# A change to a kernel

A Trainium2 kernel in raw Bass. Each change is traced through the code before it is run; then its result is given, and at the end why.

## The inputs

The reference program's inputs, by name, type and shape:

~~~text
x: float32 [4, 512, 512]
ctx_2048: float32 [4, 64, 512]
mask_BxS2_ik0: int32 [4, 64]
g_xattn: float32 [1]
g_ffn: float32 [1]
L0_xattn_Wq: float32 [512, 512]
L0_xattn_bq: float32 [512]
L0_xattn_Wk: float32 [512, 512]
L0_xattn_bk: float32 [512]
L0_xattn_Wv: float32 [512, 512]
L0_xattn_bv: float32 [512]
L0_xattn_Wo: float32 [512, 512]
L0_xattn_bo: float32 [512]
L0_xattn_ln_gamma: float32 [512]
L0_xattn_ln_beta: float32 [512]
L0_xattn_residual_scale: float32 []
L0_ffn_gate_weight: float32 [8, 512]
L0_ffn_gate_up_proj: float32 [8, 2048, 512]
L0_ffn_down_proj: float32 [8, 512, 1024]
~~~

## The kernel

This version passes the check below. Parts that the changes do not touch are left out, as marked.

~~~python
import concourse.bass as bass
from concourse import mybir
from contextlib import ExitStack
ALU = mybir.AluOpType
ACT = mybir.ActivationFunctionType
AX = mybir.AxisListType
F32 = mybir.dt.float32
F32R = mybir.dt.float32r
I32 = mybir.dt.int32
F16 = mybir.dt.float16
P = 128
H = 512
KC = H // P
NB = 4
S = 512
TT = S // P
NT = NB * TT
TOK = NB * S
T = 64
CT = (NB + 1) * T
NH, HD = 16, 32
PAIRS = NH // 2
E = 8
I = 1024
TOPK = 2
GU = 4
DH = 2
PW = 4 * 512
IC = I // P
MAXT = TOK * TOPK // P + E - 1
V_ORDER = (3, 0, 1, 2)
SLOTT = MAXT + 3
EPS = 1e-5
INV_SCALE = float(HD) ** -0.5
CLIP = 50.0 / INV_SCALE
NEG_BIG = -3.0e38
HW = H + E
def flamingo_gated_block(nc, x, ctx_t, mask, w_attn, b_cols, b_rows, gates, gate_t, w_exp, out):
    st = ExitStack()
    with st:
        def sb(name, shape, dt=F32, scope=st):
            return scope.enter_context(nc.sbuf_tensor(name, shape, dt))
        def sem(name):
            return st.enter_context(nc.semaphore(name))
        bank = [st.enter_context(nc.psum_tensor(f"bank{i}", [P, 512], F32)) for i in range(8)]
        h_dram = nc.dram_tensor("h_rows", [TOK + P, HW], F32).ap()
# ... lines 47 to 71 left out
        pa = ExitStack()
        o_un = sb("o_un", [P, KC, S], F32, pa)
        sc = sb("sc", [P, 2, S], F32, pa)
# ... lines 75 to 86 left out
        q_hi = sb("q_hi", [P, KC, S], F32R, pa)
        q_lo = sb("q_lo", [P, KC, S], F32R, pa)
# ... lines 89 to 97 left out
        v_all = sb("v_all", [P, NB + 1, H], F32, pa)
        kbd_hi = sb("kbd_hi", [P, KC, P], F32R, pa)
        kbd_lo = sb("kbd_lo", [P, KC, P], F32R, pa)
        vbd_hi = sb("vbd_hi", [P, KC, 2, 4, HD], F32R, pa)
        vbd_lo = sb("vbd_lo", [P, KC, 2, 4, HD], F32R, pa)
        hsel = sb("hsel", [P, P + NH], F32R, pa)
        bsel = sb("bsel", [NH, KC, 4, HD], F32R, pa)
        den = sb("den", [NH, S], F32, pa)
        rden = sb("rden", [NH, S], F32, pa)
        r_hi = sb("r_hi", [NH, S], F32R, pa)
        r_lo = sb("r_lo", [NH, S], F32R, pa)
        xs = sb("xs", [P, TT, H], F32, pa)
        hs = sb("hs", [P, TT, H], F32, pa)
        rows = sb("rows", [P, 4, H], F32, pa)
        o_n = sb("o_n", [P, 2, S], F32, pa)
        bcol = sb("bcol", [P, 2, KC], F32, pa)
        lim = sb("lim", [P, NB], F32, pa)
# ... lines 115 to 132 left out
        raw = sb("raw", [P, GU + DH, PW], F32, pe_)
# ... lines 134 to 173 left out
        base = sb("base", [P, E], F32, pr)
# ... lines 175 to 183 left out
        def f32(ap):
            return ap.bitcast(F32)
        wload = [sem(f"attn_weights{w}_loaded") for w in range(4)]
        cload, xload, rload, crload, setup = (sem(n) for n in
            ("constants_loaded", "x_loaded", "residual_loaded", "context_loaded", "pool_setup"))
# ... lines 189 to 196 left out
        q_mm, q_h, q_l = sem("q_product"), sem("q_hi_done"), sem("q_lo_done")
        s_mm, s_clip, s_exp, e_h, e_l = (sem(n) for n in
            ("scores_product", "scores_clipped", "exp_done", "exp_hi_done", "exp_lo_done"))
        pair_mm, o_ev, den_c, den_r, r_h, r_l, r_mm, o_nd, o_h, o_l = (sem(n) for n in
            ("pair_product", "context_copied", "sums_copied", "sums_inverted", "inverse_hi", "inverse_lo",
             "inverse_spread", "context_normalised", "o_hi_done", "o_lo_done"))
# ... lines 203 to 220 left out
        def product3(eng, psum, a_hi, a_lo, b_hi, b_lo, n=KC, first=True, last=True):
            for k in range(n):
                for j, (a, b) in enumerate(((a_hi, b_hi), (a_hi, b_lo), (a_lo, b_hi))):
                    mm = eng.matmul(psum, a(k), b(k), start=(first and k == 0 and j == 0),
                                    stop=(last and k == n - 1 and j == 2))
            return mm
        weight_halves = ((wk_hi[:, :, :], wk_lo[:, :, :]), (wv_hi[:, :, :], wv_lo[:, :, :]),
                         (w_hi[:, 0, :, :], w_lo[:, 0, :, :]), (w_hi[:, 1, :, :], w_lo[:, 1, :, :]))
        def h_bank(t, tail):
            return bank[t % 2 + (4 if tail and t >= 2 else 0)]
        def v_heads(n, q, g):
            v = v_all[g * T:g * T + T, bass.ds(n + 1 - g, 1), :].rearrange("p o (m a d) -> p (o m) a d", m=KC, a=4)
            return v[:, :, 2 * q + g, :]
        def plain(eng):
            eng.wait_ge(wload[0], 16)
        @block.sync
        def _(sp):
            sp.sem_inc(x1_store, 16 * TT)
            sp.sem_inc(h_store, 16 * TT)
            sp.dma_start(c_raw[:, :, :], ctx_t).then_inc(crload, 16)
            for w in range(2):
                sp.dma_start(raw[:, w, :], w_attn[w]).then_inc(wload[w], 16)
            sp.dma_start(xs[:, :, :], x_b[0]).then_inc(xload, 16)
            for w in range(2, 4):
                sp.dma_start(raw[:, w, :], w_attn[w]).then_inc(wload[w], 16)
            sp.wait_ge(w_lo_done, 4)
            def stores(n):
                for t in range(TT):
                    sp.wait_ge(x1_done, n * TT + t + 1)
                    sp.dma_start(out_rows[n * TT + t], xr[:, t, :]).then_inc(x1_store, 16)
                    sp.wait_ge(h_done, n * TT + t + 1)
                    sp.dma_start(h_rows[n * TT + t], dh[:, t, :]).then_inc(h_store, 16)
            def batch(b, back, front):
                if front:
                    sp.wait_ge(hs_done, b * TT + TT)
                    sp.dma_start(xs[:, :, :], x_b[b + 1]).then_inc(xload, 16)
                if back:
                    stores(b - 1)
                sp.wait_ge(x1_store, (b + 1) * 16 * TT)
                sp.dma_start(xr[:, :, :], x_b[b]).then_inc(rload, 16)
            batch(0, False, True)
            with sp.Fori(1, NB - 1) as b:
                batch(b, True, True)
            batch(NB - 1, True, False)
            sp.wait_ge(o_nd, NT)
            sp.wait_ge(e_l, NB * PAIRS)
            for p in range(2):
                sp.dma_start(raw[:, p, :], w_exp[0, p]).then_inc(raw_in[p], 16)
            sp.wait_ge(d_mm, NT)
            for p in range(2, GU):
                sp.dma_start(raw[:, p, :], w_exp[0, p]).then_inc(raw_in[p], 16)
            stores(NB - 1)
            sp.wait_ge(x1_store, 16 * (NT + TT))
            sp.wait_ge(h_store, 16 * (NT + TT))
            sp.wait_ge(lg_done, TT + NT)
            for p in range(GU, GU + DH):
                sp.dma_start(raw[:, p, :], w_exp[0, p]).then_inc(raw_in[p], 16)
            sp.wait_ge(cw_ready, 1)
            sp.dma_start(h_cw, cw[:, :, :]).then_inc(cw_store, 16)
            sp.wait_ge(gath, 16)
            with sp.Fori(1, E) as e:
                for p in range(GU):
                    sp.wait_ge(gu_split, (e - 1) * GU + p + 1)
                    sp.dma_start(raw[:, p, :], w_exp[e, p]).then_inc(raw_in[p], 16)
                for p in range(DH):
                    sp.wait_ge(dn_split, (e - 1) * DH + p + 1)
                    sp.dma_start(raw[:, GU + p, :], w_exp[e, GU + p]).then_inc(raw_in[GU + p], 16)
        @block.vector
        def _(dve):
# ... lines 290 to 292 left out
            dve.wait_ge(c_h, 1)
            dve.tensor_tensor(c_lo[:, :, :], c_raw[:, :, :], f32(c_hi[:, :, :]), ALU.subtract).then_inc(c_l, 1)
            def split_weight(w):
                hi, lo = (a.rearrange("p k n -> p (k n)") for a in weight_halves[w])
                dve.wait_ge(w_hi_done, w + 1)
                dve.tensor_tensor(lo, raw[:, w, :], f32(hi), ALU.subtract).then_inc(w_lo_done, 1)
            def ln_statistics(n, tiles=range(TT)):
                for t in tiles:
                    if t == 0:
                        dve.wait_ge(xload, (n + 1) * 16)
                    bn = dve.bn_stats(st_a[:, t, :], xs[:, t, :])
                if TT - 1 not in tiles:
                    return
                bn.then_inc(ln_stats, 1)
                plain(dve)
                dve.wait_ge(ln_stats, n + 1)
                for t in range(TT):
                    bn = dve.bn_aggr(mv_a[:, t, :], st_a[:, t, :])
                bn.then_inc(ln_mean, 1)
                dve.wait_ge(ln_mean, n + 1)
                dve.tensor_scalar(mn_a[:, :], mv_a[:, :, 0], -1.0, None, ALU.mult)
                dve.tensor_scalar(ve_a[:, :], mv_a[:, :, 1], EPS, None, ALU.add).then_inc(ln_var, 1)
            def x_low(n, k):
                dve.wait_ge(xt_h, n * KC + k + 1)
                dve.tensor_tensor(xt_lo[:, k, :], bank[k % 2][:, :], f32(xt_hi[:, k, :]),
                                  ALU.subtract).then_inc(xt_l, 1)
            def q_low(n, m):
                dve.wait_ge(q_h, n * KC + m + 1)
                dve.scalar_tensor_tensor(out=q_lo[:, m, :], in0=bank[2 + m % 2][:, :], scalar=bcol[:, 0, m:m + 1],
                                         in1=f32(q_hi[:, m, :]), op0=ALU.add, op1=ALU.subtract).then_inc(q_l, 1)
            def k_low(n):
                for g in range(4):
                    r = slice(g * HD, g * HD + HD)
                    c = slice((g % 2) * T, (g % 2) * T + T)
                    dve.wait_ge(k_h, n * 4 + g + 1)
                    dve.tensor_tensor(kbd_lo[r, :, c], k_all[r, :, bass.ds(n * T, T)], f32(kbd_hi[r, :, c]),
                                      ALU.subtract).then_inc(k_l, 1)
            def v_low(n):
                for i in range(4):
                    q, g = i // 2, i % 2
                    r = slice(g * T, g * T + T)
                    dve.wait_ge(v_h, n * 4 + i + 1)
                    dve.tensor_tensor(vbd_lo[r, :, q, 2 * q + g, :], v_heads(n, q, g),
                                      f32(vbd_hi[r, :, q, 2 * q + g, :]), ALU.subtract).then_inc(v_l, 1)
            def invert_sums(n):
                dve.wait_ge(den_c, n + 1)
                dve.reciprocal(rden[:, :], den[:, :]).then_inc(den_r, 1)
                dve.wait_ge(den_r, n + 1)
                dve.tensor_scalar(r_hi[:, :], rden[:, :], 1.0, None, ALU.mult).then_inc(r_h, 1)
                dve.wait_ge(r_h, n + 1)
                dve.tensor_tensor(r_lo[:, :], rden[:, :], f32(r_hi[:, :]), ALU.subtract).then_inc(r_l, 1)
            def normalise(n, m):
                dve.wait_ge(r_mm, n * KC + m + 1)
                dve.wait_ge(o_ev, n * KC + m + 1)
                if m >= 2:
                    dve.wait_ge(o_l, n * KC + m - 1)
                dve.tensor_tensor(o_n[:, m % 2, :], bank[m % 2][:, :], o_un[:, m, :], ALU.mult).then_inc(o_nd, 1)
            def update_and_residual(n, u, r):
                if r is not None:
# ... lines 352 to 354 left out
                    dve.scalar_tensor_tensor(out=xr[:, r, :], in0=dh[:, r, :], scalar=rs[:, r:r + 1],
                                             in1=xr[:, r, :], op0=ALU.mult, op1=ALU.add).then_inc(x1_done, 1)
                    dve.wait_ge(x1_done, n * TT + r + 1)
                    dve.bn_stats(st6h[:, r, :], xr[:, r, :]).then_inc(hstats, 1)
                if u is not None:
                    dve.wait_ge(h_store, (n + 1) * 16 * TT)
                    dve.wait_ge(d_mm, n * TT + u + 1)
                    dve.scalar_tensor_tensor(out=dh[:, u, :], in0=bank[2 + u % 2][:, :], scalar=tg[:, 2:3],
                                             in1=rows[:, 1, :], op0=ALU.mult, op1=ALU.add).then_inc(d_ready, 1)
                if r is not None:
                    plain(dve)
# ... lines 366 to 370 left out
                if r is not None:
                    dve.wait_ge(hmean, n * TT + r + 1)
                    dve.tensor_scalar(veh[:, r:r + 1], mvh[:, r, 1:2], EPS, None, ALU.add).then_inc(hvar, 1)
                if u is not None:
                    plain(dve)
                    dve.wait_ge(dstats, n * TT + u + 1)
                    dve.bn_aggr(mv[:, u, :], st6[:, u, :]).then_inc(dmean, 1)
                    dve.wait_ge(dmean, n * TT + u + 1)
                    dve.tensor_scalar(ve[:, u:u + 1], mv[:, u, 1:2], EPS, None, ALU.add).then_inc(dvar, 1)
                    dve.scalar_tensor_tensor(out=dh[:, u, :], in0=dh[:, u, :], scalar=mv[:, u, 0:1],
                                             in1=rows[:, 2, :], op0=ALU.subtract, op1=ALU.mult).then_inc(dgam, 1)
            def normalised(n, t):
                dve.wait_ge(hrstd, n * TT + t + 1)
                dve.tensor_scalar(dh[:, t, :], xr[:, t, :], mvh[:, t, 0:1], rsh[:, t:t + 1],
                                  ALU.subtract, ALU.mult).then_inc(h_done, 1)
            def keep_logits(n, t, tail=False):
                dve.wait_ge(lg_mm, n * TT + t + 1)
                dve.tensor_copy(logits_t[:, bass.ds((n * TT + t) * P, P)],
                                h_bank(t, tail)[0:E, 0:P]).then_inc(lg_done, 1)
            def batch(b, back, front):
                for s in range(PAIRS + 1):
                    if s < PAIRS:
                        dve.wait_ge(s_mm, b * PAIRS + s + 1)
                        if s >= 2 or back:
                            dve.wait_ge(s_exp, b * PAIRS + s - 1)
                        dve.tensor_scalar(sc[:, s % 2, :], bank[4 + s % 2][:, :], lim[:, bass.ds(b, 1)], -CLIP,
                                          ALU.min, ALU.max).then_inc(s_clip, 1)
                    if s == 0:
                        if back:
                            normalise(b - 1, 0)
                            normalise(b - 1, 1)
                        q_low(b, 2)
                        if back:
                            v_low(b)
                            normalise(b - 1, 2)
                            normalise(b - 1, 3)
                        q_low(b, 3)
                    if s in (1, 2) and front:
                        ln_statistics(b + 1, range(2 * s - 2, 2 * s))
                    if 4 <= s < 8 and back:
                        normalised(b - 1, s - 4)
                    if s == 4 and front:
                        x_low(b + 1, 0)
                        x_low(b + 1, 1)
                    if 2 <= s < 7 and back:
                        update_and_residual(b - 1, s - 2 if s < 6 else None, s - 3 if s > 2 else None)
                    if s == 4 and front:
                        x_low(b + 1, 2)
                        x_low(b + 1, 3)
                    if s in (6, 7) and front:
                        q_low(b + 1, s - 6)
                    if s >= 6 and back:
                        keep_logits(b - 1, s - 6)
                if front:
                    k_low(b + 1)
                if back:
                    keep_logits(b - 1, 3)
                invert_sums(b)
# ... lines 429 to 432 left out
            dve.tensor_scalar(tg[:, 2:3], gsc[:, 2:3], 0.0, 0.3, ALU.max, ALU.min).then_inc(dset, 1)
            dve.tensor_scalar(lim[:, :], mask_sb[:, :], 0.5, 2.0 * CLIP, ALU.is_gt, ALU.mult).then_inc(dset, 1)
            dve.wait_ge(dset, 2)
            dve.wait_ge(gates_ready, 1)
            dve.tensor_scalar(lim[:, :], lim[:, :], -CLIP, None, ALU.add).then_inc(dset, 1)
            dve.tensor_scalar(rows[:, 1, :], rows[:, 1, :], tg[:, 2:3], None, ALU.mult).then_inc(dset, 1)
            dve.tensor_scalar(rows[:, 2:4, :], rows[:, 2:4, :], tg[:, 0:1], None, ALU.mult).then_inc(dset, 1)
            dve.wait_ge(dset, 5)
            dve.wait_ge(kv_mm, 1)
# ... lines 442 to 445 left out
            def v_bias(i, places):
                dve.wait_ge(kv_mm, i + 2)
                for place in places:
                    dve.tensor_tensor(v_all[:, place, :], bank[2 + (place - 1) % NB][:, :], rows[:, 0, :],
                                      ALU.add).then_inc(kv_sb, 1)
# ... lines 451 to 481 left out
            def split_lo(dst, hi, p, done):
                dve.tensor_tensor(dst.rearrange("p k n -> p (k n)"), raw[:, p, :],
                                  f32(hi.rearrange("p k n -> p (k n)")), ALU.subtract).then_inc(done, 1)
            def first_gu(p):
                dve.wait_ge(gu_hi, p + 1)
                split_lo(g_lo[:, p, :, :], g_hi[:, p, :, :], p, gu_split)
            step = [0]
            def link(ins):
                step[0] += 1
                ins.then_inc(rt, 1)
                dve.wait_ge(rt, step[0])
            def bc(ap):
                return ap.to_broadcast(NE3)
# ... lines 495 to 497 left out
            def choose(c, lg, m):
                link(dve.tensor_reduce(m[:, :, 0], lg, AX.X, ALU.max))
                link(dve.tensor_tensor(eq[:, :, :], lg, bc(m[:, :, :]), ALU.is_equal))
                link(dve.scalar_tensor_tensor(out=tmp3[:, :, :], in0=eq[:, :, :], scalar=-float(E),
                                              in1=iota_e[:, :, :], op0=ALU.mult, op1=ALU.add))
                link(dve.tensor_reduce(i1[:, :, 0], tmp3[:, :, :], AX.X, ALU.min))
                link(dve.tensor_tensor(oh[:, c, :, :], iota_e2[:, :, :], bc(i1[:, :, :]), ALU.is_equal))
# ... lines 505 to 569 left out
            dve.tensor_tensor(gt_lo[:, :, :].rearrange("p k n -> p (k n)"), bank[6][:, :],
                              f32(gt_hi[:, :, :].rearrange("p k n -> p (k n)")), ALU.subtract).then_inc(gt_l, 1)
            first_gu(1)
            first_gu(2)
            first_gu(3)
            used = dve.value_load(n_tiles[0:1, 0:1], min_val=1, max_val=MAXT)
            with dve.Fori(0, used) as g:
# ... lines 577 to 579 left out
                def hidden_lo(p):
                    dve.wait_ge(hd_h, g * GU + p + 1)
                    dve.tensor_tensor(hd_lo[:, 2 * p:2 * p + 2, :].rearrange("p k n -> p (k n)"),
                                      bank[4 + p % 2][:, 0:256],
                                      f32(hd_hi[:, 2 * p:2 * p + 2, :].rearrange("p k n -> p (k n)")),
                                      ALU.subtract).then_inc(hd_l, 1)
                def next_lo(p):
                    dve.wait_ge(gu_hi, expert * GU + GU + p + 1)
                    split_lo(g_lo[:, p, :, :], g_hi[:, p, :, :], p, gu_split)
                def down_lo(p):
                    dve.wait_ge(dn_h, expert * DH + p + 1)
                    split_lo(dn_lo[:, p, :, :], dn_hi[:, p, :, :], GU + p, dn_split)
                with dve.If(first):
                    down_lo(0)
                for p in range(GU):
                    dve.wait_ge(silu_done, g * GU + p + 1)
                    dve.tensor_tensor(hid[:, p, :], silu[:, p, :], bank[p][:, 256:512], ALU.mult).then_inc(hid_done, 1)
                    if p >= 2:
                        hidden_lo(p - 2)
# ... lines 599 to 607 left out
                dve.tensor_tensor(gt_lo[:, :, :].rearrange("p k n -> p (k n)"), bank[6][:, :],
                                  f32(gt_hi[:, :, :].rearrange("p k n -> p (k n)")), ALU.subtract).then_inc(gt_l, 1)
                with dve.If(last):
                    next_lo(2)
                    next_lo(3)
        @block.gpsimd
        def _(pool):
            pool.memset(ident[:, :], 0.0).then_inc(setup, 1)
            pool.wait_ge(setup, 1)
            pool.affine_select(out=ident[:, :], in_=ident[:, :], compare_op=ALU.not_equal, fill=1.0,
                               base=0, pattern=[[-1, P]], channel_multiplier=1).then_inc(setup, 1)
            pool.memset(mhalf[:, :], -0.5).then_inc(setup, 1)
            for tile in (kbd_hi, kbd_lo, vbd_hi, vbd_lo, hsel):
                pool.memset(f32(tile[:]), 0.0).then_inc(setup, 1)
            pool.memset(rden[:, :], 1.0).then_inc(setup, 1)
            pool.wait_ge(setup, 9)
            for g in range(2):
                pool.memset(f32(hsel[g * T:g * T + T, NH - 2 + g:NH - 1 + g]), 1.0).then_inc(setup, 1)
            pool.affine_select(out=bsel[:, :, :, :], in_=rden[:, :].rearrange("p (m a d) -> p m a d", m=KC, a=4),
                               compare_op=ALU.is_equal,
                               fill=0.0, base=0, pattern=[[-4, KC], [-1, 4], [0, HD]],
                               channel_multiplier=1).then_inc(setup, 1)
            pool.dma_start(out_rows[NT], f32(kbd_hi[:, :, :]).rearrange("p k n -> p (k n)")).then_inc(pad_store, 16)
            pool.dma_start(h_rows[NT], f32(kbd_hi[:, :, :]).rearrange("p k n -> p (k n)")).then_inc(pad_store, 16)
            pool.dma_start(pad_cw, f32(kbd_hi[:, 0, 0:E])).then_inc(pad_store, 16)
            def ln_inverse(n):
                pool.wait_ge(ln_var, n + 1)
                pool.tensor_tensor(rs_a[:, :], ve_a[:, :], mhalf[:, :], ALU.pow).then_inc(ln_rstd, 1)
                pool.wait_ge(ln_rstd, n + 1)
                pool.tensor_tensor(nm_a[:, :], mn_a[:, :], rs_a[:, :], ALU.mult).then_inc(ln_bias, 1)
            def o_low(n, m):
                pool.wait_ge(o_h, n * KC + m + 1)
                pool.tensor_tensor(o_lo[:, m, :], o_n[:, m % 2, :], f32(o_hi[:, m, :]), ALU.subtract).then_inc(o_l, 1)
            def add_beta(n, t):
                pool.wait_ge(rload, (n + 1) * 16)
                pool.tensor_tensor(xr[:, t, :], xr[:, t, :], rows[:, 3, :], ALU.add).then_inc(xb_done, 1)
            def inverse_delta(n, t):
                pool.wait_ge(dvar, n * TT + t + 1)
                pool.tensor_tensor(rs[:, t:t + 1], ve[:, t:t + 1], mhalf[:, 0:1], ALU.pow).then_inc(drstd, 1)
            def inverse_h(n, t):
                pool.wait_ge(hvar, n * TT + t + 1)
                pool.tensor_tensor(rsh[:, t:t + 1], veh[:, t:t + 1], mhalf[:, 0:1], ALU.pow).then_inc(hrstd, 1)
            def batch(b, back, front):
                for s in range(PAIRS + 1):
                    if s < PAIRS:
                        pool.wait_ge(e_h, b * PAIRS + s + 1)
                        pool.tensor_tensor(ex_lo[:, s % 2, :], ex[:, s % 2, :], f32(ex_hi[:, s % 2, :]),
                                           ALU.subtract).then_inc(e_l, 1)
                    if s == 0 and back:
                        for m in range(KC):
                            o_low(b - 1, m)
                    if s == 2 and front:
                        ln_inverse(b + 1)
                    if 2 <= s < 6 and back:
                        inverse_delta(b - 1, s - 2)
                    if 3 <= s < 7 and back:
                        inverse_h(b - 1, s - 3)
                    if 1 <= s < 5 and back:
                        add_beta(b - 1, s - 1)
            pool.wait_ge(setup, 12)
            ln_inverse(0)
            def pattern(ap, pat, base_, cm):
                pool.iota(ap, pattern=pat, base=base_, channel_multiplier=cm,
                          allow_small_or_imprecise_dtypes=True).then_inc(rt_pool, 1)
            pattern(iota_e[:, :, :], [[0, NT], [1, E]], -E, 0)
            pattern(iota_e2[:, :, :], [[0, NT], [1, E]], -2 * E, 0)
# ... lines 674 to 682 left out
            pool.affine_select(out=upper[:, :], in_=upper[:, :], compare_op=ALU.is_gt, fill=0.0,
                               base=0, pattern=[[1, P]], channel_multiplier=-1).then_inc(rt_pool, 1)
            pool.affine_select(out=tri[:, :, :], in_=tri[:, :, :], compare_op=ALU.is_ge, fill=0.0,
                               base=0, pattern=[[1, E], [-1, E]], channel_multiplier=0).then_inc(rt_pool, 1)
            pool.wait_ge(dset, 5)
            batch(0, False, True)
# ... lines 689 to 699 left out
            for c in range(TOPK):
                pool.tensor_tensor(tok_tile[:, c, :, :], oh_tile[:, c, :, :],
                                   tok1[:, :].unsqueeze(2).to_broadcast([P, NT, SLOTT]), ALU.mult).then_inc(rt_pool, 1)
            pool.wait_ge(slots, 1)
            pool.wait_ge(h_store, 16 * (NT + TT))
            pool.wait_ge(cw_store, 16)
            pool.wait_ge(pad_store, 48)
            def gather():
                pool.indirect_dma_start(out=xg[:, 0:HW], out_offset=None, in_=h_dram[:, :],
                                        in_offset=bass.IndirectOffsetOnAxis(ap=g_idx[:, 0:1], axis=0)
                                        ).then_inc(gath, 16)
# ... lines 711 to 745 left out
        def _(act):
# ... lines 747 to 754 left out
            def split_weight(w):
                act.wait_ge(wload[w], 16)
                hi = weight_halves[w][0].rearrange("p k n -> p (k n)")
                act.activation(hi, raw[:, w, :], ACT.Copy).then_inc(w_hi_done, 1)
            def normalise_x(n, tiles=range(TT)):
                act.wait_ge(ln_bias, n + 1)
                for t in tiles:
                    act.activation(hs[:, t, :], xs[:, t, :], ACT.Identity, scale=rs_a[:, t:t + 1],
                                   bias=nm_a[:, t:t + 1]).then_inc(hs_done, 1)
            def x_high(n, chunks=range(KC)):
                for k in chunks:
                    act.wait_ge(xt_tr, n * KC + k + 1)
                    act.activation(xt_hi[:, k, :], bank[k % 2][:, :], ACT.Copy).then_inc(xt_h, 1)
            def q_high(n, m):
                act.wait_ge(q_mm, n * KC + m + 1)
                act.activation(q_hi[:, m, :], bank[2 + m % 2][:, :], ACT.Identity,
                               bias=bcol[:, 0, m:m + 1]).then_inc(q_h, 1)
            def k_high(n):
                for g in range(4):
                    r = slice(g * HD, g * HD + HD)
                    act.activation(kbd_hi[r, :, (g % 2) * T:(g % 2) * T + T], k_all[r, :, bass.ds(n * T, T)],
                                   ACT.Copy).then_inc(k_h, 1)
            def v_high(n):
                for i in range(4):
                    q, g = i // 2, i % 2
                    act.activation(vbd_hi[g * T:g * T + T, :, q, 2 * q + g, :], v_heads(n, q, g),
                                   ACT.Copy).then_inc(v_h, 1)
            def o_high(n, m):
                act.wait_ge(o_nd, n * KC + m + 1)
                act.activation(o_hi[:, m, :], o_n[:, m % 2, :], ACT.Copy).then_inc(o_h, 1)
            def h_copy(n, t, tail=False):
                act.wait_ge(h_tr, n * TT + t + 1)
                if tail and t >= 2:
                    act.wait_ge(lg_mm, n * TT + t - 1)
                act.activation(ht[:, t % 2, :, :].rearrange("p k n -> p (k n)"), h_bank(t, tail)[:, :],
                               ACT.Copy).then_inc(h_ev, 1)
            def batch(b, back, front):
                for s in range(PAIRS + 1):
                    if s == 0:
                        q_high(b, 2)
                    if s < PAIRS:
                        act.wait_ge(s_clip, b * PAIRS + s + 1)
                        if s >= 2 or back:
                            act.wait_ge(e_l, b * PAIRS + s - 1)
                        act.activation(ex[:, s % 2, :], sc[:, s % 2, :], ACT.Exp, scale=INV_SCALE).then_inc(s_exp, 1)
                        act.wait_ge(s_exp, b * PAIRS + s + 1)
                        if s >= 2 or back:
                            act.wait_ge(pair_mm, b * PAIRS + s - 1)
                        act.activation(ex_hi[:, s % 2, :], ex[:, s % 2, :], ACT.Copy).then_inc(e_h, 1)
                    if s == 0:
                        if back:
                            o_high(b - 1, 0)
                            o_high(b - 1, 1)
                        q_high(b, 3)
                        if back:
                            o_high(b - 1, 2)
                            o_high(b - 1, 3)
                    if s == 3 and front:
                        normalise_x(b + 1)
                    if s == 4 and front:
                        x_high(b + 1)
                    if s in (6, 7) and front:
                        q_high(b + 1, s - 6)
                    if s == PAIRS and front:
                        act.wait_ge(s_mm, b * PAIRS + PAIRS)
                        k_high(b + 1)
                    if s >= 5 and back:
                        h_copy(b - 1, s - 5)
                    if s >= 2 and s % 2 == 0:
                        act.wait_ge(pair_mm, b * PAIRS + s)
                        if s == PAIRS:
                            act.activation(den[:, :], bank[7][0:NH, :], ACT.Copy, scale=1.0 + 1e-8).then_inc(den_c, 1)
                        act.activation(o_un[:, s // 2 - 1, :], bank[6][:, :], ACT.Copy).then_inc(o_ev, 1)
                    if s == PAIRS and front:
                        v_high(b + 1)
            split_weight(0)
            split_weight(1)
            act.wait_ge(cload, 80)
            act.activation(tg[:, 0:2], gsc[:, 0:2], ACT.Tanh).then_inc(gates_ready, 1)
            normalise_x(0)
            x_high(0, range(0, 2))
            split_weight(2)
            x_high(0, range(2, KC))
            act.wait_ge(setup, 12)
            act.wait_ge(pad_store, 48)
            act.wait_ge(kv_sb, 5)
            k_high(0)
            v_high(0)
            q_high(0, 0)
            q_high(0, 1)
# ... lines 845 to 851 left out
            def split_hi(dst, p, done):
                act.activation(dst.rearrange("p k n -> p (k n)"), raw[:, p, :], ACT.Copy).then_inc(done, 1)
            def first_gu(p):
                act.wait_ge(raw_in[p], 16)
                split_hi(g_hi[:, p, :, :], p, gu_hi)
# ... lines 857 to 879 left out
                def hidden_hi(p):
                    act.wait_ge(hd_tr, g * GU + p + 1)
                    act.activation(hd_hi[:, 2 * p:2 * p + 2, :].rearrange("p k n -> p (k n)"),
                                   bank[4 + p % 2][:, 0:256], ACT.Copy).then_inc(hd_h, 1)
                def next_hi(p):
                    act.wait_ge(raw_in[p], expert * 16 + 32)
                    split_hi(g_hi[:, p, :, :], p, gu_hi)
                def down_hi(p):
                    act.wait_ge(raw_in[GU + p], expert * 16 + 16)
                    split_hi(dn_hi[:, p, :, :], GU + p, dn_h)
# ... lines 890 to 914 left out
                act.wait_ge(y_ready, g + 2)
                act.wait_ge(w_next, g + 2)
                act.activation(w_cur[:, :], w_nxt[:, :], ACT.Copy).then_inc(w_moved, 1)
        @block.tensor
        def _(pe):
            pe.sem_inc(y_ready, 1)
            pe.wait_ge(setup, 12)
            def x_transposes(n, chunks=range(KC)):
                pe.wait_ge(hs_done, n * TT + TT)
                for k in chunks:
                    if k >= 2:
                        pe.wait_ge(xt_l, n * KC + k - 1)
                    for t in range(TT):
                        tr = pe.transpose(bank[k % 2][:, t * P:(t + 1) * P], hs[:, t, k * P:(k + 1) * P], ident[:, :])
                    tr.then_inc(xt_tr, 1)
            def q_product(n, m):
                if m == 0:
                    pe.wait_ge(xt_l, n * KC + KC)
                product3(pe, bank[2 + m % 2][:, :],
                         lambda k: w_hi[:, 0, k, m * P:(m + 1) * P], lambda k: w_lo[:, 0, k, m * P:(m + 1) * P],
                         lambda k: xt_hi[:, k, :], lambda k: xt_lo[:, k, :]).then_inc(q_mm, 1)
            def scores(b, s):
                m, r = s // 2, slice((s % 2) * 64, (s % 2) * 64 + 64)
                pe.wait_ge(q_l, b * KC + m + 1)
                if s == 0:
                    pe.wait_ge(k_l, b * 4 + 4)
                if s >= 2:
                    pe.wait_ge(s_clip, b * PAIRS + s - 1)
                product3(pe, bank[4 + s % 2][:, :], lambda k: kbd_hi[r, m, :], lambda k: kbd_lo[r, m, :],
                         lambda k: q_hi[r, m, :], lambda k: q_lo[r, m, :], n=1).then_inc(s_mm, 1)
            def pv(b, s, back):
                m, j = s // 2, s % 2
                pe.wait_ge(e_l, b * PAIRS + s + 1)
                if s == 0:
                    pe.wait_ge(v_l, b * 4 + 4)
                if j == 0 and (m >= 1 or back):
                    pe.wait_ge(o_ev, b * KC + m)
                if s == 0 and back:
                    pe.wait_ge(den_c, b)
                product3(pe, bank[6][:, :],
                         lambda k: vbd_hi[:, m, j, :, :].rearrange("p a d -> p (a d)"),
                         lambda k: vbd_lo[:, m, j, :, :].rearrange("p a d -> p (a d)"),
                         lambda k: ex_hi[:, j, :], lambda k: ex_lo[:, j, :], n=1, first=(j == 0), last=(j == 1))
                at = NH - 2 - 2 * s
                for a, e_ in enumerate((ex_hi, ex_lo)):
                    mm = pe.matmul(bank[7][:, :], hsel[:, at:at + P], e_[:, j, :],
                                   start=(s == 0 and a == 0), stop=(s == PAIRS - 1 and a == 1))
                mm.then_inc(pair_mm, 1)
            def spread(n, m):
                if m == 0:
                    pe.wait_ge(r_l, n + 1)
                    pe.wait_ge(lg_done, n * TT + TT)
                if m >= 2:
                    pe.wait_ge(o_nd, n * KC + m - 1)
                for a, r_ in enumerate((r_hi, r_lo)):
                    mm = pe.matmul(bank[m % 2][:, :], bsel[:, m, :, :].rearrange("p a d -> p (a d)"), r_[:, :],
                                   start=(a == 0), stop=(a == 1))
                mm.then_inc(r_mm, 1)
            def o_product(n, t):
                if t >= 2:
                    pe.wait_ge(d_ready, n * TT + t - 1)
                for k in range(KC):
                    if t == 0:
                        pe.wait_ge(o_l, n * KC + k + 1)
                    mm = product3(pe, bank[2 + t % 2][:, :],
                                  lambda _: o_hi[:, k, t * P:(t + 1) * P], lambda _: o_lo[:, k, t * P:(t + 1) * P],
                                  lambda _: w_hi[:, 1, k, :], lambda _: w_lo[:, 1, k, :],
                                  n=1, first=(k == 0), last=(k == KC - 1))
                mm.then_inc(d_mm, 1)
            def h_transposes(n, t, tail=False):
                pe.wait_ge(h_done, n * TT + t + 1)
                if t >= 2 and not tail:
                    pe.wait_ge(lg_done, n * TT + TT + t - 1)
                for k in range(KC):
                    tr = pe.transpose(h_bank(t, tail)[:, k * P:(k + 1) * P], dh[:, t, k * P:(k + 1) * P], ident[:, :])
                tr.then_inc(h_tr, 1)
            def logits_by_token(tiles):
                for t in tiles:
                    pe.wait_ge(lg_done, TT + t + 1)
                    tr = pe.transpose(bank[3][:, t * E:(t + 1) * E], logits_t[:, t * P:(t + 1) * P], ident[0:E, 0:E])
                return tr
            def router(n, t, tail=False):
                pe.wait_ge(h_ev, n * TT + t + 1)
                for k in range(KC):
                    mm = pe.matmul(h_bank(t, tail)[0:E, 0:P], gate_w[:, k, :], ht[:, t % 2, k, :],
                                   start=(k == 0), stop=(k == KC - 1))
                mm.then_inc(lg_mm, 1)
            def batch(b, back, front):
                for s in range(PAIRS + 1):
                    if s < PAIRS:
                        scores(b, s)
                    if s == 0:
                        pe.wait_ge(q_l, b * KC + 1)
                        q_product(b, 2)
                        if back:
                            spread(b - 1, 0)
                            spread(b - 1, 1)
                        pe.wait_ge(q_l, b * KC + 2)
                        q_product(b, 3)
                        if back:
                            spread(b - 1, 2)
                            spread(b - 1, 3)
                    if s == 4:
                        pv(b, s - 1, back)
                    if s == 4 and front:
                        x_transposes(b + 1, range(0, 2))
                    if 2 <= s < 6 and back:
                        if s == 2:
                            pe.wait_ge(q_l, b * KC + 3)
                        if s == 3:
                            pe.wait_ge(q_l, b * KC + 4)
                        o_product(b - 1, s - 2)
                    if s == 4 and front:
                        x_transposes(b + 1, range(2, KC))
                    if s in (6, 7) and front:
                        if back:
                            pe.wait_ge(d_ready, b * TT + s - 7)
                        q_product(b + 1, s - 6)
                    if s >= 6 and back:
                        router(b - 1, s - 6)
                    if s in (5, 6) and back:
                        if front:
                            pe.wait_ge(xt_l, b * KC + KC + s - 2)
                        else:
                            pe.wait_ge(lg_done, b * TT)
                    if s >= 5 and back:
                        h_transposes(b - 1, s - 5)
                    if s >= 1 and s != 4:
                        pv(b, s - 1, back)
                if back:
                    router(b - 1, 3)
            pe.wait_ge(c_l, 1)
            pe.wait_ge(w_lo_done, 1)
            for m in range(KC):
                mm = product3(pe, bank[6 + m // 2][:, (m % 2) * NB * T:(m % 2 + 1) * NB * T],
                              lambda k: wk_hi[:, k, m * P:(m + 1) * P], lambda k: wk_lo[:, k, m * P:(m + 1) * P],
                              lambda k: c_hi[:, k, 0:NB * T], lambda k: c_lo[:, k, 0:NB * T])
            mm.then_inc(kv_mm, 1)
            pe.wait_ge(w_lo_done, 2)
            for i, n in enumerate(V_ORDER):
                two = slice(n * T, n * T + 2 * T)
                product3(pe, bank[2 + n][:, :], lambda k: c_hi[:, k, two], lambda k: c_lo[:, k, two],
                         lambda k: wv_hi[:, k, :], lambda k: wv_lo[:, k, :]).then_inc(kv_mm, 1)
                if i < 2:
                    x_transposes(0, range(2 * i, 2 * i + 2))
# ... lines 1060 to 1086 left out
            for s in range(1, NT + 1):
                mm = pe.matmul(bank[0][:, s * E:width], ones[:, :], selv[:, 0:width - s * E],
                               start=False, stop=(s == NT), skip_group_check=True)
            mm.then_inc(rt_pe, 1)
            for c in range(TOPK):
                pe.wait_ge(rt_pool, 13 + c)
# ... lines 1093 to 1098 left out
            def slot_rows(n):
                pe.wait_ge(gath, n * 16 + 16)
                for k in range(KC):
                    tr = pe.transpose(bank[6][:, k * P:(k + 1) * P], xg[:, k * P:(k + 1) * P], ident[:, :])
                tr.then_inc(gt_tr, 1)
# ... lines 1104 to 1107 left out
                def hidden_t(p):
                    pe.wait_ge(hid_done, g * GU + p + 1)
                    pe.wait_ge(hd_l, g * GU + p + 1)
                    for c in range(2):
                        tr = pe.transpose(bank[4 + p % 2][:, c * P:(c + 1) * P], hid[:, p, c * P:(c + 1) * P], ident[:, :])
                    tr.then_inc(hd_tr, 1)
                def down(c):
                    if c % 2 == 0:
                        pe.wait_ge(hd_l, g * GU + c // 2 + 3)
                    if c % 4 == 0:
                        pe.wait_ge(dn_split, expert * DH + c // 4 + 1)
                    if c == 0:
                        pe.wait_ge(y_ready, g + 1)
                    mm = product3(pe, bank[7][:, :], lambda k: hd_hi[:, c, :], lambda k: hd_lo[:, c, :],
                                  lambda k: dn_hi[:, c // 4, c % 4, :], lambda k: dn_lo[:, c // 4, c % 4, :],
                                  n=1, first=(c == 0), last=(c == IC - 1))
                    if c == IC - 1:
                        mm.then_inc(y_mm, 1)
# ... lines 1126 to 1142 left out
def kernel(x, ctx_2048, mask_BxS2_ik0, g_xattn, g_ffn, L0_xattn_Wq, L0_xattn_bq, L0_xattn_Wk, L0_xattn_bk,
# ... lines 1144 to 1148 left out
    def c(a):
        return np.ascontiguousarray(np.asarray(a))
    def by_rows(w):
        return np.asarray(w).T.reshape(-1, P, w.shape[0]).transpose(1, 0, 2)
    mask = np.tile(np.asarray(mask_BxS2_ik0).T, (2, 1))
# ... lines 1154 to 1166 left out
    for name, a in ins.items():
        arrays[f"in_{name}"] = c(a)
        aps[name] = nc.dram_tensor(f"in_{name}", a.shape, mybir.dt.from_np(a.dtype), kind="ExternalInput").ap()
    out = nc.dram_tensor("out_rows", [TOK + P, H], F32, kind="ExternalOutput").ap()
# ... lines 1171 to 1174 left out
~~~

## The check

Each version is built for the chip and then run in the instruction-level simulator with its race detector on. The run must end, and the outputs must be finite and agree with the reference within bounds. A version can fail by a data race, a semaphore race, a deadlock, NaN or inf, wrong values, a read of memory that it has not written, or a refusal by the build. The simulator fills memory that was never written with NaN and refuses most reads of bytes that still belong to an earlier tile. The race detector takes semaphore waits and drains, with what follows from them, as order. Queue order serves between TensorE's matmuls and transposes, except in the row-tile case below; on another engine it does not order a compute instruction's write after an earlier compute instruction's read, whatever the distance. It also counts as data races, when nothing orders them, two engines on one PSUM bank and 32-partition quadrant, reads included; two matmuls from different row tiles of one tiling mode into one bank and quadrant; and two Pool instructions in which different Q7 cores both read or both write the same 16 partitions, the cores being counted from each operand's start partition. A wait on an engine's compute instruction covers its earlier compute instructions. Most reads of SBUF or PSUM bytes last written under another tensor's name are refused, padding included.

## Change 1, to the kernel above

~~~diff
--- before.py
+++ after.py
@@ -35,6 +35,7 @@
 CLIP = 50.0 / INV_SCALE
 NEG_BIG = -3.0e38
 HW = H + E
+LO_ROW = 32
 def flamingo_gated_block(nc, x, ctx_t, mask, w_attn, b_cols, b_rows, gates, gate_t, w_exp, out):
     st = ExitStack()
     with st:
@@ -101,11 +102,10 @@
         vbd_hi = sb("vbd_hi", [P, KC, 2, 4, HD], F32R, pa)
         vbd_lo = sb("vbd_lo", [P, KC, 2, 4, HD], F32R, pa)
         hsel = sb("hsel", [P, P + NH], F32R, pa)
-        bsel = sb("bsel", [NH, KC, 4, HD], F32R, pa)
+        bsel = sb("bsel", [P, KC, 4, HD], F32R, pa)
         den = sb("den", [NH, S], F32, pa)
-        rden = sb("rden", [NH, S], F32, pa)
-        r_hi = sb("r_hi", [NH, S], F32R, pa)
-        r_lo = sb("r_lo", [NH, S], F32R, pa)
+        rden = sb("rden", [LO_ROW + NH, S], F32, pa)
+        r_two = sb("r_two", [P, S], F32R, pa)
         xs = sb("xs", [P, TT, H], F32, pa)
         hs = sb("hs", [P, TT, H], F32, pa)
         rows = sb("rows", [P, 4, H], F32, pa)
@@ -336,11 +336,12 @@
                                       f32(vbd_hi[r, :, q, 2 * q + g, :]), ALU.subtract).then_inc(v_l, 1)
             def invert_sums(n):
                 dve.wait_ge(den_c, n + 1)
-                dve.reciprocal(rden[:, :], den[:, :]).then_inc(den_r, 1)
+                dve.reciprocal(rden[0:NH, :], den[:, :]).then_inc(den_r, 1)
                 dve.wait_ge(den_r, n + 1)
-                dve.tensor_scalar(r_hi[:, :], rden[:, :], 1.0, None, ALU.mult).then_inc(r_h, 1)
+                dve.tensor_scalar(r_two[0:NH, :], rden[0:NH, :], 1.0, None, ALU.mult).then_inc(r_h, 1)
                 dve.wait_ge(r_h, n + 1)
-                dve.tensor_tensor(r_lo[:, :], rden[:, :], f32(r_hi[:, :]), ALU.subtract).then_inc(r_l, 1)
+                dve.tensor_tensor(r_two[LO_ROW:LO_ROW + NH, :], rden[0:NH, :], f32(r_two[0:NH, :]),
+                                  ALU.subtract).then_inc(r_l, 1)
             def normalise(n, m):
                 dve.wait_ge(r_mm, n * KC + m + 1)
                 dve.wait_ge(o_ev, n * KC + m + 1)
@@ -396,15 +397,13 @@
                         dve.tensor_scalar(sc[:, s % 2, :], bank[4 + s % 2][:, :], lim[:, bass.ds(b, 1)], -CLIP,
                                           ALU.min, ALU.max).then_inc(s_clip, 1)
                     if s == 0:
-                        if back:
-                            normalise(b - 1, 0)
-                            normalise(b - 1, 1)
                         q_low(b, 2)
                         if back:
                             v_low(b)
-                            normalise(b - 1, 2)
-                            normalise(b - 1, 3)
                         q_low(b, 3)
+                    if s < 2 and back:
+                        normalise(b - 1, 2 * s)
+                        normalise(b - 1, 2 * s + 1)
                     if s in (1, 2) and front:
                         ln_statistics(b + 1, range(2 * s - 2, 2 * s))
                     if 4 <= s < 8 and back:
@@ -617,16 +616,19 @@
             pool.affine_select(out=ident[:, :], in_=ident[:, :], compare_op=ALU.not_equal, fill=1.0,
                                base=0, pattern=[[-1, P]], channel_multiplier=1).then_inc(setup, 1)
             pool.memset(mhalf[:, :], -0.5).then_inc(setup, 1)
-            for tile in (kbd_hi, kbd_lo, vbd_hi, vbd_lo, hsel):
+            for tile in (kbd_hi, kbd_lo, vbd_hi, vbd_lo, hsel, bsel, r_two):
                 pool.memset(f32(tile[:]), 0.0).then_inc(setup, 1)
             pool.memset(rden[:, :], 1.0).then_inc(setup, 1)
-            pool.wait_ge(setup, 9)
+            pool.wait_ge(setup, 11)
             for g in range(2):
                 pool.memset(f32(hsel[g * T:g * T + T, NH - 2 + g:NH - 1 + g]), 1.0).then_inc(setup, 1)
-            pool.affine_select(out=bsel[:, :, :, :], in_=rden[:, :].rearrange("p (m a d) -> p m a d", m=KC, a=4),
-                               compare_op=ALU.is_equal,
-                               fill=0.0, base=0, pattern=[[-4, KC], [-1, 4], [0, HD]],
-                               channel_multiplier=1).then_inc(setup, 1)
+            for i, row in enumerate((0, LO_ROW)):
+                pool.wait_ge(setup, 13 + i)
+                pool.affine_select(out=bsel[row:row + NH, :, :, :],
+                                   in_=rden[row:row + NH, :].rearrange("p (m a d) -> p m a d", m=KC, a=4),
+                                   compare_op=ALU.is_equal,
+                                   fill=0.0, base=0, pattern=[[-4, KC], [-1, 4], [0, HD]],
+                                   channel_multiplier=1).then_inc(setup, 1)
             pool.dma_start(out_rows[NT], f32(kbd_hi[:, :, :]).rearrange("p k n -> p (k n)")).then_inc(pad_store, 16)
             pool.dma_start(h_rows[NT], f32(kbd_hi[:, :, :]).rearrange("p k n -> p (k n)")).then_inc(pad_store, 16)
             pool.dma_start(pad_cw, f32(kbd_hi[:, 0, 0:E])).then_inc(pad_store, 16)
@@ -653,9 +655,9 @@
                         pool.wait_ge(e_h, b * PAIRS + s + 1)
                         pool.tensor_tensor(ex_lo[:, s % 2, :], ex[:, s % 2, :], f32(ex_hi[:, s % 2, :]),
                                            ALU.subtract).then_inc(e_l, 1)
-                    if s == 0 and back:
-                        for m in range(KC):
-                            o_low(b - 1, m)
+                    if s < 2 and back:
+                        o_low(b - 1, 2 * s)
+                        o_low(b - 1, 2 * s + 1)
                     if s == 2 and front:
                         ln_inverse(b + 1)
                     if 2 <= s < 6 and back:
@@ -664,7 +666,7 @@
                         inverse_h(b - 1, s - 3)
                     if 1 <= s < 5 and back:
                         add_beta(b - 1, s - 1)
-            pool.wait_ge(setup, 12)
+            pool.wait_ge(setup, 15)
             ln_inverse(0)
             def pattern(ap, pat, base_, cm):
                 pool.iota(ap, pattern=pat, base=base_, channel_multiplier=cm,
@@ -802,13 +804,10 @@
                             act.wait_ge(pair_mm, b * PAIRS + s - 1)
                         act.activation(ex_hi[:, s % 2, :], ex[:, s % 2, :], ACT.Copy).then_inc(e_h, 1)
                     if s == 0:
-                        if back:
-                            o_high(b - 1, 0)
-                            o_high(b - 1, 1)
                         q_high(b, 3)
-                        if back:
-                            o_high(b - 1, 2)
-                            o_high(b - 1, 3)
+                    if s < 2 and back:
+                        o_high(b - 1, 2 * s)
+                        o_high(b - 1, 2 * s + 1)
                     if s == 3 and front:
                         normalise_x(b + 1)
                     if s == 4 and front:
@@ -835,7 +834,7 @@
             x_high(0, range(0, 2))
             split_weight(2)
             x_high(0, range(2, KC))
-            act.wait_ge(setup, 12)
+            act.wait_ge(setup, 15)
             act.wait_ge(pad_store, 48)
             act.wait_ge(kv_sb, 5)
             k_high(0)
@@ -918,7 +917,7 @@
         @block.tensor
         def _(pe):
             pe.sem_inc(y_ready, 1)
-            pe.wait_ge(setup, 12)
+            pe.wait_ge(setup, 15)
             def x_transposes(n, chunks=range(KC)):
                 pe.wait_ge(hs_done, n * TT + TT)
                 for k in chunks:
@@ -933,15 +932,18 @@
                 product3(pe, bank[2 + m % 2][:, :],
                          lambda k: w_hi[:, 0, k, m * P:(m + 1) * P], lambda k: w_lo[:, 0, k, m * P:(m + 1) * P],
                          lambda k: xt_hi[:, k, :], lambda k: xt_lo[:, k, :]).then_inc(q_mm, 1)
-            def scores(b, s):
-                m, r = s // 2, slice((s % 2) * 64, (s % 2) * 64 + 64)
+            def scores(b, m):
                 pe.wait_ge(q_l, b * KC + m + 1)
-                if s == 0:
+                if m == 0:
                     pe.wait_ge(k_l, b * 4 + 4)
-                if s >= 2:
-                    pe.wait_ge(s_clip, b * PAIRS + s - 1)
-                product3(pe, bank[4 + s % 2][:, :], lambda k: kbd_hi[r, m, :], lambda k: kbd_lo[r, m, :],
-                         lambda k: q_hi[r, m, :], lambda k: q_lo[r, m, :], n=1).then_inc(s_mm, 1)
+                else:
+                    pe.wait_ge(s_clip, b * PAIRS + 2 * m)
+                for j, (k_, q_) in enumerate(((kbd_hi, q_hi), (kbd_hi, q_lo), (kbd_lo, q_hi))):
+                    for half in range(2):
+                        r = slice(half * 64, half * 64 + 64)
+                        mm = pe.matmul(bank[4 + half][:, :], k_[r, m, :], q_[r, m, :], start=(j == 0), stop=(j == 2))
+                        if j == 2:
+                            mm.then_inc(s_mm, 1)
             def pv(b, s, back):
                 m, j = s // 2, s % 2
                 pe.wait_ge(e_l, b * PAIRS + s + 1)
@@ -966,10 +968,8 @@
                     pe.wait_ge(lg_done, n * TT + TT)
                 if m >= 2:
                     pe.wait_ge(o_nd, n * KC + m - 1)
-                for a, r_ in enumerate((r_hi, r_lo)):
-                    mm = pe.matmul(bank[m % 2][:, :], bsel[:, m, :, :].rearrange("p a d -> p (a d)"), r_[:, :],
-                                   start=(a == 0), stop=(a == 1))
-                mm.then_inc(r_mm, 1)
+                pe.matmul(bank[m % 2][:, :], bsel[:, m, :, :].rearrange("p a d -> p (a d)"), r_two[:, :],
+                          start=True, stop=True).then_inc(r_mm, 1)
             def o_product(n, t):
                 if t >= 2:
                     pe.wait_ge(d_ready, n * TT + t - 1)
@@ -1001,19 +1001,16 @@
                 mm.then_inc(lg_mm, 1)
             def batch(b, back, front):
                 for s in range(PAIRS + 1):
-                    if s < PAIRS:
-                        scores(b, s)
+                    if s < PAIRS and s % 2 == 0:
+                        scores(b, s // 2)
                     if s == 0:
                         pe.wait_ge(q_l, b * KC + 1)
                         q_product(b, 2)
+                        pe.wait_ge(q_l, b * KC + 2)
+                        q_product(b, 3)
                         if back:
                             spread(b - 1, 0)
                             spread(b - 1, 1)
-                        pe.wait_ge(q_l, b * KC + 2)
-                        q_product(b, 3)
-                        if back:
-                            spread(b - 1, 2)
-                            spread(b - 1, 3)
                     if s == 4:
                         pv(b, s - 1, back)
                     if s == 4 and front:
@@ -1041,6 +1038,9 @@
                         h_transposes(b - 1, s - 5)
                     if s >= 1 and s != 4:
                         pv(b, s - 1, back)
+                    if s == 1 and back:
+                        spread(b - 1, 2)
+                        spread(b - 1, 3)
                 if back:
                     router(b - 1, 3)
             pe.wait_ge(c_l, 1)
~~~

### Trace

1. Hunks in order.
- `LO_ROW = 32` is added.
- `bsel` goes to P rows, `rden` to 48 rows, and `r_hi`/`r_lo` become one `r_two` [P, S].
- `invert_sums` writes hi to rows 0-15 and lo to rows 32-47.
- DVE `normalise` moves to pairs at s=0 and s=1, after the `q_low` calls.
- Pool setup gains two memsets and a second `affine_select`; the `setup` counts become 11, 13, 14, 15.
- Pool `o_low` and ACT `o_high` are paired over s=0,1.
- Waits on `setup` go from 12 to 15 on Pool, ACT and PE.
- `scores(b, m)` interleaves two 64-row tiles into banks 4 and 5.
- `spread` becomes one matmul of K=128. PE `batch` runs scores at even s, `q_product(b, 3)` before the spreads, and spreads 2,3 after `pv(b, 0)`.

2. Setup counts. ident gives 1, its affine_select 2, mhalf 3, seven tiles 10, rden 11. `pool.wait_ge(setup, 11)` fits. The hsel memsets make 12 and 13. The loop waits 13, increments to 14, waits 14, increments to 15. All three engines wait for 15, which is reached.

3. Pool core clashes. `bsel[32:48]` counts its core from start partition 32, whereas the whole-tile memset used another core for those rows. That memset is behind wait 11, and the same wait covers the reads of `rden`. The hsel memsets also follow wait 11, and the first affine_select waits for 13.

4. Contents of bsel. Row p keeps 1.0 where p - 4m - a == 0. For row 32 the same `base=0` is used. Is the channel counted from the operand's first partition? If so the block repeats rows 0-15. If it were absolute, 32+p-4m-a would be zero nowhere (maximum 4m+a is 15), and the lo part would drop out. The Trainium skill does not say. The form of the instruction, one start address and an active channel count, favours relative counting. This stays a residual risk of small wrong values.

5. Unwritten rows. A K=128 matmul reads all rows of `bsel` and `r_two`. Both are in the memset list under their own names, so rows 16-31 and 48-127 are zero. `invert_sums` never touches those rows. The sum is 1·hi + 1·lo, as before.

6. Legality of `dve.tensor_tensor(r_two[32:48], rden[0:NH], f32(r_two[0:NH]))`. Both SBUF inputs start at partition 0, so the two-input quadrant rule of the Trainium skill's VectorE page is met. That page's check compares inputs only; the output may start in another quadrant, and 32 is a quadrant start.

7. Order on r_two. The first DVE write follows `den_c`, which comes from ACT after `setup` 15. In batch b, `invert_sums(b)` overwrites r_two at the end. Its last reader, `spread(b-1, 3)`, is behind `dve.wait_ge(r_mm, n * KC + m + 1)` in `normalise(b-1, 3)` at s=1. PE reads after `r_l`, whose instruction follows `r_h`.

8. Scores, banks. For m=0: (kbd_hi,q_hi) half 0 to bank 4, half 1 to bank 5, then the other two products alternately. Each bank gets start at j=0 and stop at j=2. Could two row tiles meet in one bank? No: half 0 only writes `bank[4]`, half 1 only `bank[5]`.

9. Scores, waits. m=1 waits `s_clip` b*8+2, so both clips are done; m=3 waits b*8+6. For m=0 there is no s_clip wait, but `pv(b-1, 7)` waited for `e_l` (b-1)*8+8, which follows exp 7 and so clip 7. Bank 5 is now written earlier in batch 0, before `q_l` 2. `k_l` 4 is still awaited first; whether the V bias reads of bank 5 precede `k_low(0)` on DVE is in left-out lines. V_ORDER makes bank 5 the first V product.

10. s_mm. Half 0's third matmul raises it to b*8+1 and half 1's to b*8+2. DVE clip 0 waits for the first and reads bank 4. Can half 1's increment meet that wait? The Trainium skill's TensorE page says matmuls start and complete in program order, tiles of different rows included, so half 0 increments first. The check, however, withholds queue order across row tiles of one tiling mode where they write one bank and quadrant, and these two incrementing matmuls are adjacent; formerly full-height matmuls sat between. If the detector applies that exemption to increments too, this is a semaphore race or an unordered bank 4 read. The printed text leaves this open. For `k_high`, which waits for b*8+8, the count needs both increments, so it is safe either way.

11. Deadlock, s=0. PE: scores 0, q_product 2 (needs `q_l` b*4+1), q_product 3 (`q_l` b*4+2, from the previous batch), spreads 0 and 1 (`r_l`, `lg_done` n*4+4, also previous). DVE: clip 0, q_low 2, v_low, q_low 3, normalise 0, 1. ACT: q_high 2, exp 0, q_high 3, o_high 0, 1. Pool: e_l, o_low 0, 1. Nothing looks forward.

12. s=1. PE pv(b,0) needs `e_l` b*8+1 and `v_l`, both from s=0, then spreads 2, 3 need `o_nd` n*4+1 and +2. DVE clip 1 needs s_mm b*8+2, already given; normalise 2 needs `r_mm` +3 and `o_l` +1, both reachable. At s=2 scores 1 needs clip 1, and `o_product` needs `o_l` +1 to +4, finished by Pool at s=1.

13. s=4 and s=6. Scores 2 need clip 3, after DVE's s=2 body, which needs `d_mm` +1 from PE s=2. Scores 3 need clip 5, after the s=4 body: `x_low` 0..3 and `d_mm` +3, both issued by PE at s=4. Clip 7 needs DVE's s=6 body: `q_mm` and `lg_mm` from PE s=6. No cycle.

14. Banks 0-3. Bank 0 for spread 2 waits for `o_nd` of normalise 0. `x_transposes(b+1)` at s=4 follows `o_product`'s `o_l` waits, hence normalise 3. `q_product(b,3)` into bank 3 follows `q_low(b,1)`; `o_product` into banks 2 and 3 waits `q_l` b*4+3 and b*4+4.

15. o_n and o_un. normalise m≥2 waits `o_l` m-1. Normalise 0 of the next batch is behind later `e_l` → `s_exp` chains from Pool. o_un[0] is rewritten at ACT s=2, after ACT's own `o_high` waits on `o_nd`.

16. Space. Rows cost nothing extra; one 2 KiB tensor goes away, so later tensors of `pa` (from xs on) move down 2 KiB. Expert buffers that share those bytes now overlap different neighbours; their layout is left out, so this cannot be settled.

17. Weighing. No certain fault appears. The riskiest new access is the clip's read of bank 4 after `s_mm` b*8+1, closed by in-order matmul completion, with the detector's row-tile rule as the doubt. Second are the affine_select channel origin and the shifted overlay. The forecast is a pass.

Verdict before the run: it passes the check (chance of passing: 66 in 100).

### Result

The version passed the check. It also gave the right result on a Trainium2 chip.

## Why change 1 passed

A near version failed with a data race:

~~~text
RaceCondition: Single-core race (core 0)
WRITE(raw) without proper synchronization with prior op WRITE(sc) which is Pool instruction #16, but this WRITE is only synchronized with Pool instructions through #4. The current op is SDMA packets on HWDGE queue of SP (qSPDynamicHW) engines 0,1,2,3,4,5,6,7,8,9,10,11,12,13,14,15 (#2 on engine 0).
Prior Instruction I-1308 :  PL Memset out=[dt.float32@sc_set:[[1024, 48], [1, 512]]] mode=Const constant=1065353216  update:S[pool_setup]++1
[cut]
~~~

From that version to this one:

~~~diff
--- before.py
+++ after.py
@@ -105,5 +105,5 @@
         bsel = sb("bsel", [P, KC, 4, HD], F32R, pa)
         den = sb("den", [NH, S], F32, pa)
-        rden = sb("rden", [NH, S], F32, pa)
+        rden = sb("rden", [LO_ROW + NH, S], F32, pa)
         r_two = sb("r_two", [P, S], F32R, pa)
         xs = sb("xs", [P, TT, H], F32, pa)
@@ -337,9 +337,9 @@
             def invert_sums(n):
                 dve.wait_ge(den_c, n + 1)
-                dve.reciprocal(rden[:, :], den[:, :]).then_inc(den_r, 1)
+                dve.reciprocal(rden[0:NH, :], den[:, :]).then_inc(den_r, 1)
                 dve.wait_ge(den_r, n + 1)
-                dve.tensor_scalar(r_two[0:NH, :], rden[:, :], 1.0, None, ALU.mult).then_inc(r_h, 1)
+                dve.tensor_scalar(r_two[0:NH, :], rden[0:NH, :], 1.0, None, ALU.mult).then_inc(r_h, 1)
                 dve.wait_ge(r_h, n + 1)
-                dve.tensor_tensor(r_two[LO_ROW:LO_ROW + NH, :], rden[:, :], f32(r_two[0:NH, :]),
+                dve.tensor_tensor(r_two[LO_ROW:LO_ROW + NH, :], rden[0:NH, :], f32(r_two[0:NH, :]),
                                   ALU.subtract).then_inc(r_l, 1)
             def normalise(n, m):
@@ -619,11 +619,12 @@
             for tile in (kbd_hi, kbd_lo, vbd_hi, vbd_lo, hsel, bsel, r_two):
                 pool.memset(f32(tile[:]), 0.0).then_inc(setup, 1)
-            pool.memset(sc[0:LO_ROW + NH, 0, :], 1.0).then_inc(setup, 1)
+            pool.memset(rden[:, :], 1.0).then_inc(setup, 1)
             pool.wait_ge(setup, 11)
             for g in range(2):
                 pool.memset(f32(hsel[g * T:g * T + T, NH - 2 + g:NH - 1 + g]), 1.0).then_inc(setup, 1)
-            for row in (0, LO_ROW):
+            for i, row in enumerate((0, LO_ROW)):
+                pool.wait_ge(setup, 13 + i)
                 pool.affine_select(out=bsel[row:row + NH, :, :, :],
-                                   in_=sc[row:row + NH, 0, :].rearrange("p (m a d) -> p m a d", m=KC, a=4),
+                                   in_=rden[row:row + NH, :].rearrange("p (m a d) -> p m a d", m=KC, a=4),
                                    compare_op=ALU.is_equal,
                                    fill=0.0, base=0, pattern=[[-4, KC], [-1, 4], [0, HD]],
~~~

The easiest place to break was the new 48-row block of ones. It is written during setup, before SP has waited on any Pool work, and `raw` shares bytes with early tensors. The near version put the ones in `sc` with `pool.memset(sc[0:LO_ROW + NH, 0, :], 1.0)`.

The message names both tensors: `WRITE(raw)` by SP's DMA queue against `WRITE(sc)`, Pool instruction #16, with 48 rows of 512. The DMA is likely one of the opening weight loads, `sp.dma_start(raw[:, w, :], w_attn[w])`. The printed lines before them contain no wait on `setup`, and the message says the DMA is ordered only with Pool instructions through #4. The deciding rule is the check's: writes to the same bytes, TensorE's among themselves aside, need semaphore waits or drains, with what follows from them, as order. The overlap comes from the message; the exact addresses are left out.

In this version `pool.memset(rden[:, :], 1.0)` keeps the block out of `sc`. The base kernel already filled `rden` at this point; widening it to `LO_ROW + NH` rows adds partitions but no bytes per partition. The clips still write `sc`, but only behind `s_mm`: PE's printed waits on `w_lo_done` 1 and 2 come before the scores, so the splits of weights 0 and 1 have read `raw` by then. PE's wait on `w_lo_done` 3, for weight 2, is in left-out lines. The waits `setup` 13 and 14 also differ, but the message does not concern them.

Elsewhere, clip 0 needs only the first `s_mm` increment; matmuls completing in program order, a skill-page rule, protects it.

The trace in hindsight. The forecast was right. Steps 2, 5, 7 and 10 to 14 carried it: setup reaches 15, all rows read are zeroed, and no wait looks forward. The trace never asked whether the early memset of the ones could meet SP's unguarded `raw` loads, the risk that the near run exposed; step 16 considered shared bytes only for the shifted tensors. Step 4 rested on a guess about the channel origin, step 9 and step 16 on left-out lines. The pass settles step 10's row-tile doubt and step 16's overlay doubt for the checker. Right results in both runs agree with relative counting in step 4, though a run with absolute counting was not run.

To carry over. When setup code borrows or enlarges a scratch tensor, check whether its bytes are shared with a buffer that a DMA fills at kernel start, and which semaphore orders the two writes.
